# A change to a kernel

A Trainium2 kernel in raw Bass. Each change is traced through the code before it is run; then its result is given, and at the end why.

## The inputs

From the reference program:

~~~python
kernel_name = 'mk_xattn_seq_d2_seqx_r4_954af4'
~~~

The reference program's inputs, by name, type and shape:

~~~text
x: float32 [16, 256, 512]
ctx_2048: float32 [16, 256, 512]
mask_1x1xSxS2_fc1: float32 [1, 1, 256, 256]
mask_Bx1xSxS2_ff1: float32 [16, 1, 256, 256]
L0_xattn_ln1_s: float32 [512]
L0_xattn_ln1_b: float32 [512]
L0_xattn_w_qkv: float32 [512, 1536]
L0_xattn_b_qkv: float32 [1536]
L0_xattn_w_ao: float32 [512, 512]
L0_xattn_b_ao: float32 [512]
L0_xattn_ln2_s: float32 [512]
L0_xattn_ln2_b: float32 [512]
L0_xattn_w_q: float32 [512, 512]
L0_xattn_b_q: float32 [512]
L0_xattn_w_kv: float32 [512, 1024]
L0_xattn_b_kv: float32 [1024]
L0_xattn_w_co: float32 [512, 512]
L0_xattn_b_co: float32 [512]
L0_xattn_ln3_s: float32 [512]
L0_xattn_ln3_b: float32 [512]
L0_xattn_w1: float32 [512, 2048]
L0_xattn_b1: float32 [2048]
L0_xattn_w2: float32 [2048, 512]
L0_xattn_b2: float32 [512]
L1_xattn_ln1_w: float32 [512]
L1_xattn_ln1_b: float32 [512]
L1_xattn_ln2_w: float32 [512]
L1_xattn_ln2_b: float32 [512]
L1_xattn_maa_x: float32 [512]
L1_xattn_maa_w: float32 [512]
L1_xattn_maa_k: float32 [512]
L1_xattn_maa_v: float32 [512]
L1_xattn_maa_r: float32 [512]
L1_xattn_maa_g: float32 [512]
L1_xattn_maa_w1: float32 [512, 160]
L1_xattn_maa_w2: float32 [5, 32, 512]
L1_xattn_time_decay: float32 [512]
L1_xattn_decay_w1: float32 [512, 64]
L1_xattn_decay_w2: float32 [64, 512]
L1_xattn_faaaa: float32 [32, 16, 1]
L1_xattn_Wr: float32 [512, 512]
L1_xattn_Wk: float32 [512, 512]
L1_xattn_Wv: float32 [512, 512]
L1_xattn_Wg: float32 [512, 512]
L1_xattn_Wo: float32 [512, 512]
L1_xattn_gn_w: float32 [512]
L1_xattn_gn_b: float32 [512]
L1_xattn_fmaa_k: float32 [512]
L1_xattn_fmaa_r: float32 [512]
L1_xattn_fWk: float32 [512, 512]
L1_xattn_fWr: float32 [512, 512]
L1_xattn_fWv: float32 [512, 512]
~~~

## The kernel

This version passes the check below. Parts that the changes do not touch are left out, as marked.

~~~python
from contextlib import ExitStack
import numpy as np
from concourse import mybir
F32 = mybir.dt.float32
F32R = mybir.dt.float32r
ALU = mybir.AluOpType
ACT = mybir.ActivationFunctionType
AX = mybir.AxisListType.X
P = 128
B, T, C = 16, 256, 512
KC = C // P
TC = T // P
NH, HD = 16, 32
HPC = P // HD
# ... lines 15 to 20 left out
SCALE = float(HD) ** -0.5
# ... lines 22 to 32 left out
class Units:
    def __init__(self, uses):
        self.uses = uses
        self.at = {name: i for i, (name, _, _) in enumerate(uses)}
        self.per = {}
        self.order = {}
        for name, _, reader in uses:
# ... lines 40 to 52 left out
    def before(self, it, name):
        here = self.at[name]
        same = [u for u in self.uses if u[1] == self.unit(name)]
        k = same.index(self.uses[here])
# ... lines 57 to 63 left out
        nc.vector.bn_stats(stats[:, tc, :], x[:, tc, :])
    nc.vector.drain()
    for tc in range(TC):
        nc.vector.bn_aggr(mv[:, tc, :], stats[:, tc, :])
    nc.vector.drain()
    return nc.vector.tensor_scalar(ve[:, :], mv[:, :, 1], EPS, None, ALU.add)
def layernorm_apply(nc, x, mv, rstd, xhat):
    for tc in range(TC):
        last = nc.vector.tensor_scalar(xhat[:, tc, :], x[:, tc, :], mv[:, tc, 0:1], rstd[:, tc:tc + 1],
                                       ALU.subtract, ALU.mult)
    return last
def flat_parts(x):
    return x[:, :, :].rearrange("p c n -> p (c n)")
def attentions(nc, d, w, dsem):
    tag = "a_"
    LN_S, LN_B = ("ln1_s", "ln2_s"), ("ln1_b", "ln2_b")
    B_Q, B_K, B_V = ("b_q", "b_qx"), ("b_k", "b_kx"), ("b_v", "b_vx")
    SELF, CROSS = 0, 1
    LT = 3
    FILLS = {0: ["q3"], 1: ["k2"], 2: ["k3"], 3: ["ctx2"], 4: ["ctx3", "v0"], 5: ["v1"], 6: ["out0", "encT0"], 7: ["lnT0", "lnT1"], 8: ["encT1"], 9: ["out1", "q0"], 10: ["k0"], 11: ["ctx0", "q1"], 12: ["k1"], 13: ["q2"], 14: ["ctx1"]}
    AT = {"xb": 1, "root": 4, "stats": 4, "apply": 6}
    SPLIT_AT = {"q": (2, 3, 7, 8), "k": (2, 3, 4, 5), "v": (10, 11, 12, 13), "o": (12, 13, 14, 15)}
    PART = {"attn": ("k2", "q3", "k3", "v0", "v1", "ctx0", "ctx1"), "lag": ("ctx2", "ctx3", "out0", "out1"),
            "front": ("encT0", "encT1", "lnT0", "lnT1", "q0", "k0", "q1", "k1", "q2")}
    PART_OF = {name: part for part, names in PART.items() for name in names}
    SHIFT = {"attn": 0, "lag": -1, "front": 1}
    units = Units([(name, i % 4, "act" if name in ("lnT0", "lnT1", "v0", "v1") else "dve")
                   for i, name in enumerate(name for n in range(NH) for name in FILLS.get(n, []))])
    with ExitStack() as ctx:
        def sb(name, *shape, dtype=F32):
            return ctx.enter_context(nc.sbuf_tensor(tag + name, list(shape), dtype))
        def split(name, *shape):
            return sb(name + "_high", *shape, dtype=F32R), sb(name + "_low", *shape, dtype=F32R)
        def sem(name):
            return ctx.enter_context(nc.semaphore(tag + name))
        x_in = w["x_in"]
        xb = w["x_out"]
        lnT = sb("lnT", P, KC, T)
        ln_parts = split("ln", P, KC, T)
        enc = sb("enc", P, TC, C)
        src_parts = (ln_parts, split("enc", P, KC, T))
        parts_qk = sb("parts_qk", P, 2, 4, 2, T, dtype=F32R)
        HIGH, LOW = {"q": 1, "k": 2}, {"q": 0, "k": 3}
        SLOTS = (slice(1, 3), slice(1, 4, 2), slice(0, 3, 2))
        stack = sb("stack", 3 * HD, 2, HPC, KC, T, dtype=F32R)
        v = sb("v", P, TC, C)
        ctx_parts = split("ctx", P, KC, T)
        weights = {n: [flat_parts(x)[:, i * KC * C:(i + 1) * KC * C].rearrange("p (c n) -> p c n", c=KC) for i in range(2)]
                   for n, x in zip("qk", w["w1_first"])}
        weights.update({n: split("w_" + n, P, KC, C) for n in ("v", "o")})
        mask_in = sb("mask_in", P, TC, T)
        mask = sb("mask", P, TC, T)
        mneg = sb("mneg", P, TC, T)
        t = sb("t", P, 2, TC, T)
        prob = sb("prob", P, 4, TC, T)
        probT = sb("probT", P, 2 * HPC, TC, T)
        raw = sb("raw", P, 3, 2, C)
        stage = {"q": prob[:, :, :, :].rearrange("p c s t -> p c (s t)"),
                 "k": probT[:, 0:KC, :, :].rearrange("p c s t -> p c (s t)"),
                 "v": probT[:, KC:2 * KC, :, :].rearrange("p c s t -> p c (s t)"),
                 "o": raw[:, 0:2, :, :].rearrange("p a c n -> p (a c) n")}
        HALVES = [(name, i) for name in "kqvo" for i in range(2)]
        tmin = sb("tmin", P, NH, TC)
        psums = sb("psums", P, NH, TC)
        rsums = sb("rsums", P, NH, TC)
        stats = sb("stats", P, TC, 6)
        mv = sb("mv", P, TC, 2)
        ve = sb("ve", P, TC)
        rstd = sb("rstd", P, TC)
        row_out = sb("row_out", P, 2, C)
        ps = ctx.enter_context(nc.psum_tensor(tag + "ps", [P, 4, 512], F32))
        ps_s = ctx.enter_context(nc.psum_tensor(tag + "ps_s", [P, 2, TC, T], F32))
        ps_t = ctx.enter_context(nc.psum_tensor(tag + "ps_t", [P, 2, TC, T], F32))
        row_loaded, x_loaded, xb_loaded = sem("row_loaded"), sem("x_loaded"), sem("xb_loaded")
        enc_loaded, mask_loaded, out_stored = sem("enc_loaded"), sem("mask_loaded"), sem("out_stored")
        mask_released = sem("mask_released")
        filled = sem("filled")
        emptied = {"act": sem("emptied_act"), "dve": sem("emptied_dve")}
        stats_ready, rstd_ready, xhat_ready = sem("stats_ready"), sem("rstd_ready"), sem("xhat_ready")
        xb_ready, out_ready = sem("xb_ready"), sem("out_ready")
        weight_loaded, half_loaded = {n: sem("loaded_" + n) for n in weights}, [sem(f"half_loaded_{i}") for i in range(3)]
        weight_high, weight_split = sem("weight_high"), {n: sem("split_" + n) for n in weights}
        high_ready, ln_split, qk_split = sem("high_ready"), sem("ln_split"), sem("qk_split")
        stacked = [sem(f"stacked_{g}") for g in range(HPC)]
        s_filled, t_ready = sem("s_filled"), sem("t_ready")
        exp_done, rsum_ready, prob_ready = sem("exp_done"), sem("rsum_ready"), sem("prob_ready")
        pt_filled, pt_copied = sem("pt_filled"), sem("pt_copied")
        w1_loaded, w1_high = [sem(f"w1_loaded_{c}") for c in range(KC)], sem("w1_high")
        x_d, x2_d, x3_d, enc_d = [d[n].rearrange("b (c p) n -> b p c n", p=P) for n in ("x", "x2", "x3", "ctx_2048")]
        mask_d = d["mask_cross"].rearrange("b o (c p) n -> b p (o c) n", p=P)
        self_d = d["mask_self"].rearrange("a o (c p) n -> p (a o c) n", p=P)
        weights_d = {"q": ((d["w_qkv"], 0), (d["w_q"], 0)), "k": ((d["w_qkv"], 1), (d["w_kv"], 0)),
                     "v": ((d["w_qkv"], 2), (d["w_kv"], 1)), "o": ((d["w_ao"], 0), (d["w_co"], 0))}
        def head(k, h):
            return k * NH + (h + 1)
        def behind(k, n, lag):
            return (k, n - lag) if n >= lag else (k - 1, n - lag + NH)
        def first(k):
            return isinstance(k, int) and k == 0
        def normed(k, parts):
            return "front" in parts or isinstance(k, int) and k == 2 * B - 1
        def present(name, parts):
            return PART_OF[name] in parts and not (name[:-1] == "encT" and parts["front"] == SELF)
        SPLIT = [name for n in range(NH) for name in FILLS.get(n, []) if name[:-1] in ("q", "k", "ctx", "encT")]
        QK = [name for name in SPLIT if name[0] in "qk"]
        LATE = len([name for name in QK if PART_OF[name] == "attn"])
        def high_done(k, name):
            return (k + 1) * len(SPLIT) + (SPLIT.index(name) + 1)
        def iterations(engine, body):
            body(-1, {"front": SELF})
            body(0, {"attn": SELF, "front": SELF})
            with engine.Fori(1, B - 1) as k:
                body(k, {"attn": SELF, "lag": SELF, "front": SELF})
            body(B - 1, {"attn": SELF, "lag": SELF, "front": CROSS})
            body(B, {"attn": CROSS, "lag": SELF, "front": CROSS})
            with engine.Fori(B + 1, 2 * B - 1) as k:
                body(k, {"attn": CROSS, "lag": CROSS, "front": CROSS})
            body(2 * B - 1, {"attn": CROSS, "lag": CROSS})
            body(2 * B, {"lag": CROSS})
        def quarter(name, c, phase):
            high, low = [x[:, c, :] for x in weights[name]]
            if phase == SELF:
                return high, low, stage[name][:, c, :]
            return high, low, raw[:, HALVES.index((name, c // 2)) % 3, c % 2, :]
        W1_AT = (4, 5, 6, 7, 8, 9, 10, 11)
        def w1_stage(c):
            return raw[:, c, :, :] if c < 3 else enc[:, :, :]
        def w1_eighths(k, n):
            for i in [W1_AT.index(n)] if isinstance(k, int) and k == 2 * B - 1 and n in W1_AT else []:
                high, low = [x[:, i // 2, i % 2 * C:i % 2 * C + C] for x in w["w1_first"]]
                yield i, high, low, w1_stage(i // 2)[:, i % 2, :]
        LAST_USE = {"q": (B, "q3"), "k": (B, "k3"), "v": (B, "v1"), "o": (B + 1, "out1")}
        def quarters_at(k, n, names):
            meet = {"q": B - 1, "k": B - 1, "v": B - 1, "o": B}
            return [(name, SPLIT_AT[name].index(n)) for name in names
                    if isinstance(k, int) and k == meet[name] and n in SPLIT_AT[name]]
        with nc.Block() as block:
            @block.sync
            def _(sp):
                def matrix(name, phase):
                    src, third = weights_d[name][phase]
                    return src.rearrange("(c p) n -> p c n", p=P)[:, :, third * C:(third + 1) * C]
                def load_weight(name):
                    sp.dma_start(stage[name], matrix(name, SELF)).then_inc(weight_loaded[name], 16)
                sp.sem_inc(out_stored, 16)
                sp.dma_start(x_in[:, :, :], x_d[0]).then_inc(x_loaded, 16)
                load_weight("q")
                sp.dma_start(w["ident"][:, :], d["ident"]).then_inc(dsem["ident"], 16)
                sp.dma_start(w["cols"][:, :], d["cols"]).then_inc(dsem["cols"], 16)
                load_weight("k")
                sp.dma_start(mask_in[:, :, :], self_d).then_inc(mask_loaded, 16)
                load_weight("v")
                load_weight("o")
# ... lines 217 to 235 stand in the diff
                    else:
                        sp.wait_ge(out_stored, 16 * (k - B) + 32)
                        src = x2_d[k - B]
                    sp.dma_start(buffer[:, :, :], src).then_inc(loaded, 16)
                def load_front(k, phase):
                    sp.wait_ge(filled, units.filled(k - 1, "lnT1"))
                    load_x(k, phase, x_in, x_loaded)
                    if phase == CROSS:
                        sp.wait_ge(filled, units.filled(k - 1, "encT1"))
                        sp.dma_start(enc[:, :, :], enc_d[k - B]).then_inc(enc_loaded, 16)
                def load_mask(k):
                    sp.wait_ge(mask_released, k - B + 1)
                    sp.dma_start(mask_in[:, :, :], mask_d[k - B]).then_inc(mask_loaded, 16)
                def load_xb(k, phase):
                    if not first(k):
                        sp.wait_ge(out_stored, 16 * k + 16)
                    load_x(k, phase, xb, xb_loaded)
                def store(k, phase):
                    sp.wait_ge(out_ready, k + 1)
                    dst = x2_d[k] if phase == SELF else x3_d[k - B]
                    done = dsem["x3_stored"] if isinstance(k, int) and k == 2 * B - 1 else out_stored
                    sp.dma_start(dst, xb[:, :, :]).then_inc(done, 16)
                def load_half(name, i):
                    at = HALVES.index((name, i))
                    if at < 3:
                        sp.wait_ge(weight_split["o"], KC)
                    else:
                        before, half = HALVES[at - 3]
# ... lines 264 to 283 stand in the diff
                load_mask(B)
# ... lines 285 to 307 stand in the diff
                    if c == 3:
                        sp.wait_ge(filled, units.filled(2 * B - 1, "encT1"))
                    sp.dma_start(w1_stage(c), d["w1"].rearrange("(c p) (h a n) -> p c h a n", p=P, h=2, a=2)[:, c, 0, :, :]
                                 ).then_inc(w1_loaded[c], 16)
                second_pair(2 * B - 1)
                store(2 * B - 2, CROSS)
                load_xb(2 * B - 1, CROSS)
                store(2 * B - 1, CROSS)
            @block.gpsimd
            def _(pool):
                nc.gpsimd.memset(w["neghalf"][:, :], -0.5)
                nc.gpsimd.drain()
                def split_quarter(name, c, phase):
                    high, low, whole = quarter(name, c, phase)
                    if phase == SELF:
                        pool.wait_ge(weight_loaded[name], 16)
                    else:
                        pool.wait_ge(filled, units.filled(*LAST_USE[name]))
                        at = HALVES.index((name, c // 2))
                        pool.wait_ge(half_loaded[at % 3], 16 * (at // 3) + 16)
                    nc.gpsimd.tensor_copy(high, whole)
                    nc.gpsimd.drain()
                    nc.gpsimd.tensor_tensor(low, whole, high, ALU.subtract).then_inc(weight_split[name], 1)
                def body(k, parts):
                    for n in range(NH):
                        if n == AT["xb"] and "lag" in parts:
                            pool.wait_ge(xb_loaded, 16 * k)
                            nc.gpsimd.tensor_tensor(xb[:, :, :], xb[:, :, :],
                                                    row_out[:, parts["lag"], :].unsqueeze(1).to_broadcast([P, TC, C]),
                                                    ALU.add).then_inc(xb_ready, 1)
                        kk, h = behind(k, n, 1)
                        if ("lag" if n < 1 else "attn") in parts:
                            pool.wait_ge(rsum_ready, head(kk, h))
                            nc.gpsimd.tensor_tensor(prob[:, h % 4, :, :], prob[:, h % 4, :, :],
                                                    rsums[:, h, :].unsqueeze(2).to_broadcast([P, TC, T]),
                                                    ALU.mult).then_inc(prob_ready, 1)
                        if n == AT["root"] and normed(k, parts):
                            pool.wait_ge(stats_ready, k + 2)
                            nc.gpsimd.tensor_tensor(rstd[:, :], ve[:, :], w["neghalf"][:, :],
                                                    ALU.pow).then_inc(rstd_ready, 1)
                        for name, c in quarters_at(k, n, ("q", "v", "o")):
                            split_quarter(name, c, CROSS)
                    if isinstance(k, int) and k == -1:
                        for name in ("k", "v", "o"):
                            for c in range(KC):
                                split_quarter(name, c, SELF)
                        pool.wait_ge(row_loaded, 32)
                iterations(pool, body)
            @block.scalar
            def _(act):
                act.wait_ge(dsem["cols"], 16)
                act.sem_inc(emptied["act"], units.per["act"])
                def high_quarter(name, c, phase):
                    high, low, whole = quarter(name, c, phase)
                    if phase == SELF:
                        act.wait_ge(weight_loaded[name], 16)
                    else:
                        act.wait_ge(filled, units.filled(*LAST_USE[name]))
                        at = HALVES.index((name, c // 2))
                        act.wait_ge(half_loaded[at % 3], 16 * (at // 3) + 16)
                    nc.scalar.copy(high, whole).then_inc(weight_high, 1)
                for c in range(KC):
                    high_quarter("q", c, SELF)
                def move(k, name, phase):
                    u = ps[:, units.unit(name), :]
                    two = u.rearrange("p (a n) -> p a n", a=2)
                    i = int(name[-1])
                    if name[:-1] == "encT":
                        act.wait_ge(filled, units.filled(k + 1, name))
                        nc.scalar.copy(src_parts[phase][0][:, 2 * i:2 * i + 2, :], two).then_inc(high_ready, 1)
                    elif name[:-1] == "lnT":
                        act.wait_ge(filled, units.filled(k + 1, name))
                        for a in range(2):
                            nc.scalar.activation(lnT[:, 2 * i + a, :], two[:, a, :], ACT.Identity,
                                                 bias=col(w["cols"], LN_B[phase], 2 * i + a),
                                                 scale=col(w["cols"], LN_S[phase], 2 * i + a))
                        nc.scalar.drain()
                        nc.scalar.copy(ln_parts[0][:, 2 * i:2 * i + 2, :],
                                       lnT[:, 2 * i:2 * i + 2, :]).then_inc(emptied["act"], 1)
                    elif name[0] == "v":
                        act.wait_ge(filled, units.filled(k + 1, name))
                        nc.scalar.copy(v[:, i, :], u).then_inc(emptied["act"], 1)
                    elif name[0] in "qk":
                        act.wait_ge(filled, units.filled(k + 1, name))
                        nc.scalar.activation(parts_qk[:, i // 2, HIGH[name[0]], i % 2, :], u[:, 0:T], ACT.Identity,
# ... lines 393 to 398 left out
                def body(k, parts):
                    for n in range(NH):
# ... lines 401 to 408 left out
                        if ("lag" if n < LT else "attn") in parts:
                            act.wait_ge(pt_filled, head(kk, h))
                            g = h // HPC
                            if not first(kk) or g >= 2:
                                act.wait_ge(filled, units.filled(kk + 1, f"ctx{(g + 2) % 4}"))
                            nc.scalar.copy(probT[:, h % (2 * HPC), :, :], ps_t[:, h % 2, :, :]).then_inc(pt_copied, 1)
# ... lines 415 to 424 left out
                        for i, high, _, whole in w1_eighths(k, n):
# ... lines 426 to 430 left out
            def _(dve):
# ... lines 432 to 443 left out
                def move(k, name, parts):
# ... lines 445 to 470 left out
                    else:
# ... lines 472 to 474 left out
                        else:
                            high, low = [parts_qk[:, i // 2, x[name[0]], i % 2, :] for x in (HIGH, LOW)]
# ... lines 477 to 479 left out
                        if name in QK:
# ... lines 481 to 503 left out
                            nc.vector.reciprocal(rsums[:, h, :], psums[:, h, :]).then_inc(rsum_ready, 1)
                        if n == AT["stats"] and normed(k, parts):
                            if "front" in parts:
                                dve.wait_ge(x_loaded, 16 * k + 32)
                            else:
                                dve.wait_ge(dsem["x_next"], 16)
                            layernorm_stats(nc, x_in, stats, mv, ve).then_inc(stats_ready, 1)
                        if n == AT["apply"] and normed(k, parts):
                            dve.wait_ge(rstd_ready, k + 2)
                            layernorm_apply(nc, x_in, mv, rstd, x_in).then_inc(xhat_ready, 1)
                            if isinstance(k, int) and k == -1:
                                for c in range(KC):
                                    low_quarter("q", c, SELF)
                        for name, c in quarters_at(k, n - 1, ("k",)):
                            low_quarter(name, c, CROSS)
                        for i, high, low, whole in w1_eighths(k, n - 1):
                            dve.wait_ge(w1_high, i + 1)
                            nc.vector.tensor_tensor(low, whole, high, ALU.subtract)
                        for name in FILLS.get(n - 1, []):
                            move(k, name, parts)
                    for name in FILLS.get(NH - 1, []):
                        move(k, name, parts)
                iterations(dve, body)
            @block.tensor
            def _(pe):
                pe.wait_ge(dsem["ident"], 16)
                def product(out, stationary, moving):
                    (sh, sl), (mh, ml) = stationary, moving
                    for c in range(KC):
                        nc.tensor.matmul(out, sh[:, c, :], mh[:, c, :], start=(c == 0), stop=False)
                        nc.tensor.matmul(out, sh[:, c, :], ml[:, c, :], start=False, stop=False)
                        op = nc.tensor.matmul(out, sl[:, c, :], mh[:, c, :], start=False, stop=(c == KC - 1))
                    return op
                def fill(k, name, phase):
                    u = ps[:, units.unit(name), :]
                    two = u.rearrange("p (a n) -> p a n", a=2)
                    what, i = name[:-1], int(name[-1])
                    if what in ("encT", "lnT"):
                        if what == "lnT":
                            pe.wait_ge(xhat_ready, k + 2)
                        else:
                            pe.wait_ge(enc_loaded, 16 * (k - B) + 32)
                        src = x_in if what == "lnT" else enc
                        for a in range(2):
                            for tc in range(TC):
                                op = nc.tensor.transpose(two[:, a, tc * P:(tc + 1) * P],
                                                         src[:, tc, (2 * i + a) * P:(2 * i + a + 1) * P],
                                                         w["ident"][:, :])
                    elif what in ("q", "k"):
                        if name == "q0":
                            pe.wait_ge(weight_split["q"], KC * (phase + 1))
                            pe.wait_ge(ln_split, 2 * k + 4)
                        if name == "k0":
                            pe.wait_ge(weight_split["k"], KC * (phase + 1))
                            if phase == CROSS:
                                pe.wait_ge(emptied["dve"], units.emptied(k + 1, "encT1"))
                        op = product(u[:, 0:T], [x[:, :, i * P:(i + 1) * P] for x in weights[what]],
                                     ln_parts if what == "q" else src_parts[phase])
                    elif what == "v":
                        if i == 0:
                            pe.wait_ge(weight_split["v"], KC * (phase + 1))
                        op = product(u, [x[:, :, i * P:(i + 1) * P] for x in src_parts[phase]], weights["v"])
                    elif what == "out":
                        if i == 0:
                            pe.wait_ge(weight_split["o"], KC * (phase + 1))
                            pe.wait_ge(emptied["dve"], units.emptied(k + 1, "ctx3"))
                        op = product(u, [x[:, :, i * P:(i + 1) * P] for x in ctx_parts], weights["o"])
                    else:
                        kk = k + SHIFT[PART_OF[name]]
                        if i == 0:
                            pe.wait_ge(emptied["act"], units.emptied(k + 1, "v1"))
                        pe.wait_ge(pt_copied, head(kk, HPC * i + HPC - 1))
                        for kc in range(TC):
                            for g in range(HPC):
                                h = HPC * i + g
                                op = nc.tensor.matmul(u[HD * g:HD * (g + 1), 0:T], v[:, kc, h * HD:(h + 1) * HD],
                                                      probT[:, h % (2 * HPC), kc, :],
                                                      start=(kc == 0), stop=(kc == TC - 1))
                    op.then_inc(filled, 1)
                def body(k, parts):
# ... lines 584 to 591 stand in the diff
                                op = nc.tensor.matmul(ps_s[:, n % 2, tc, :], stack[:, 0, g, m, tc * P:(tc + 1) * P],
                                                      stack[:, 1, g, m, :], start=True, stop=True)
                            op.then_inc(s_filled, 1)
                        kk, h = behind(k, n, LT)
                        if ("lag" if n < LT else "attn") in parts:
                            pe.wait_ge(prob_ready, head(kk, h))
                            if not first(kk) or h >= 2:
                                pe.wait_ge(pt_copied, head(kk, h - 2))
                            for kc in range(TC):
                                for tc in range(TC):
                                    op = nc.tensor.transpose(ps_t[:, h % 2, kc, tc * P:(tc + 1) * P],
                                                             prob[:, h % 4, tc, kc * P:(kc + 1) * P], w["ident"][:, :])
                            op.then_inc(pt_filled, 1)
                        for name in FILLS.get(n, []):
                            reader, value = units.before(k + 1, name)
                            if present(name, parts):
                                pe.wait_ge(emptied[reader], value)
                                fill(k, name, parts[PART_OF[name]])
                            else:
                                nc.tensor.drain()
                                pe.wait_ge(emptied[reader], value)
                                pe.sem_inc(filled, 1)
                iterations(pe, body)
def phase_b(nc, d, w, dsem):
    with ExitStack() as ctx:
        def sb(name, *shape, dtype=F32):
            return ctx.enter_context(nc.sbuf_tensor("b_" + name, list(shape), dtype))
        def split(name, *shape):
            return sb(name + "_high", *shape, dtype=F32R), sb(name + "_low", *shape, dtype=F32R)
        def sem(name):
            return ctx.enter_context(nc.semaphore("b_" + name))
        NU = FC // 2
        units = Units([(f"up{i}", i % 6, "act") for i in range(NU)] +
                      [("down0", 6, "dve"), ("lnT0", 2, "act"), ("lnT1", 3, "act"), ("down1", 7, "dve")])
        x_in = w["x_in"]
        xb = sb("xb", P, TC, C)
        x4 = w["x_out"]
        shared = sb("shared", P, 6, C * TC)
        lnT = shared[:, 0, :].rearrange("p (c n) -> p c n", c=KC)
        h, hh = [shared[:, i:i + 2, :].rearrange("p s (u a n) -> p (s u) a n", u=2, a=2) for i in (1, 3)]
        act2 = shared[:, 5, :].rearrange("p (u a n) -> p u a n", u=2, a=2)
        ln_parts = split("ln", P, KC, T)
        act_parts = split("act", P, FC, T)
        HALF = FF // 2
        w1_parts, w2_parts = (w["w1_first"], split("w1", P, KC, HALF)), split("w2", P, FC, C)
        stats = sb("stats", P, TC, 6)
        mv = sb("mv", P, TC, 2)
        ve = sb("ve", P, TC)
        rstd = sb("rstd", P, TC)
        row_b2 = sb("row_b2", P, C)
        ps = ctx.enter_context(nc.psum_tensor("b_ps", [P, 8, 512], F32))
        row_loaded, x_loaded, x4_stored = sem("row_loaded"), sem("x_loaded"), sem("x4_stored")
        weights_loaded = [sem(f"weights_loaded_{i}") for i in range(KC + FC // 2)]
        weight_high, weight_split, ln_split = sem("weight_high"), sem("weight_split"), sem("ln_split")
        filled = sem("filled")
        emptied = {"act": sem("emptied_act"), "dve": sem("emptied_dve")}
        stats_ready, rstd_ready, xhat_ready = sem("stats_ready"), sem("rstd_ready"), sem("xhat_ready")
        xb_ready, x4_ready = sem("xb_ready"), sem("x4_ready")
        inner_ready, tanh_ready, gelu_ready = sem("inner_ready"), sem("tanh_ready"), sem("gelu_ready")
        gelu_high, gelu_split = sem("gelu_high"), sem("gelu_split")
        x_d = d["x3"].rearrange("b (c p) n -> b p c n", p=P)
        x4_d = d["x4"].rearrange("b (c p) n -> b p c n", p=P)
        w1_d, w2_d = [d[n].rearrange("(c p) n -> p c n", p=P) for n in ("w1", "w2")]
        pieces = [(w1_d[:, c, HALF:FF], [x[:, c, :] for x in w1_parts[1]]) for c in range(KC)]
        pieces += [(w2_d[:, 2 * i:2 * i + 2, :],
                    [x[:, 2 * i:2 * i + 2, :].rearrange("p c n -> p (c n)") for x in w2_parts])
                   for i in range(FC // 2)]
        W1, W2 = range(KC), range(KC, KC + FC // 2)
        def stage(i):
            if i in W1:
                return shared[:, 1 + i, :]
            return [flat_parts(xb), flat_parts(x_in), shared[:, 0, :], flat_parts(x4)][i % 4]
        def first(it):
            return isinstance(it, int) and it == 0
        def before_first(it):
            return isinstance(it, int) and it < 0
        with nc.Block() as block:
            @block.sync
            def _(sp):
                sp.sem_inc(x4_stored, 16)
                sp.sem_inc(x_loaded, 16)
                for i, (src, _) in enumerate(pieces):
# ... lines 674 to 685 left out
                sp.dma_start(row_b2[:, :], d["rows"][ROWS.index("b2")].partition_broadcast(P)).then_inc(row_loaded, 16)
# ... lines 687 to 699 left out
            def _(pool):
# ... lines 701 to 716 left out
            def _(act):
# ... lines 718 to 769 left out
            def _(dve):
# ... lines 771 to 832 left out
            def _(pe):
# ... lines 834 to 889 left out
def phase_c(nc, d, out, w, dsem):
    MIX = ("w", "k", "r", "v", "g")
    SLOT = {"k": 0, "w": 1, "v": 0, "r": 1, "g": 2}
    MIX_0 = ("k", "w", "r", "v", "g")
    FILLS = {0: (["mw0", "mk0"], ["mw1", "mk1"]), 1: (["g0"], ["y0", "y1"]), 2: (["g1", "dec1"], []), 3: (["k0"], ["k1", "mr0", "mv0"]), 4: ([], ["zT0", "zT1"]), 5: (["mr1", "mv1"], ["o0"]), 6: (["o1"], ["r0"]), 7: ([], ["r1", "mg0", "dec20"]), 8: ([], ["bonus0", "bonus1", "xcT0", "xcT1"]), 9: (["mg1", "dec21"], ["v0"]), 10: ([], ["v1"]), 11: (["kk0"], ["rr0", "kk1"]), 12: ([], ["rr1"]), 13: (["xaT0", "xaT1"], []), 14: (["kv0"], ["kv1"]), 15: ([], ["t"])}
    FILLS_0 = {0: ([], ["Xt"]), 1: (["g0"], ["mw0", "mk0"]), 2: (["mw1", "mk1"], ["g1"]), 3: ([], ["dec1", "k0"]), 4: ([], ["k1"]), 5: ([], ["mr0", "mv0"]), 6: (["mr1", "mv1"], []), 7: ([], ["r0"]), 8: ([], ["r1"]), 9: (["y0", "y1"], ["v0"]), 10: (["bonus0"], ["bonus1", "mg0", "dec20"]), 11: (["v1"], ["mg1", "dec21"]), 12: (["zT1", "o0", "o1"], ["xcT0", "xcT1", "kk0", "rr0", "kk1", "rr1"]), 13: (["xaT0", "xaT1"], []), 14: (["kv0"], ["kv1"]), 15: ([], ["t"])}
# ... lines 896 to 900 left out
    PART_OF = {"g0": "wkv", "g1": "wkv", "xaT0": "norm", "xaT1": "norm", "t": "t", "Xt": "t"}
# ... lines 902 to 912 left out
    for u in (units, units_0):
        assert [(n, u.unit(n), u.order[n]) for n, _, _ in u.uses[-len(TAIL):]] == [(n, units.unit(n), units.order[n]) for n in TAIL]
# ... lines 915 to 922 left out
    with ExitStack() as ctx:
        def sb(name, *shape, dtype=F32):
            return ctx.enter_context(nc.sbuf_tensor("c_" + name, list(shape), dtype))
        def sem(name):
            return ctx.enter_context(nc.semaphore("c_" + name))
# ... lines 928 to 996 left out
        def pair(x, i):
# ... lines 998 to 1012 left out
        PASSED_BY = [n for n, _, _ in units.uses[:units.at["xaT0"]]]
# ... lines 1014 to 1028 left out
        with nc.Block() as block:
            @block.sync
            def _(sp):
# ... lines 1032 to 1099 left out
            def _(pool):
# ... lines 1101 to 1109 left out
                def inverse_deviation(name, count):
                    _, mv, ve, rstd, shift = norm[name]
# ... lines 1112 to 1132 left out
                def back(k, n, other):
# ... lines 1134 to 1146 left out
                    for at, x, done in ((AT["add_k"], xk2, 1), (AT["add_r"], xr2, 2)):
                        if n == at:
                            pool.wait_ge(scaled2, 2 * k - 2 + done)
# ... lines 1150 to 1186 left out
            def _(act):
# ... lines 1188 to 1218 left out
                def normalise(name, src, dst):
                    _, _, _, rstd, shift = norm[name]
# ... lines 1221 to 1230 left out
                def move(k, name, par):
# ... lines 1232 to 1236 left out
                    done = emptied["act"]
                    if what == "g":
                        if i == 0 and not before(k, 1):
                            act.wait_ge(g_used, k)
                        nc.scalar.activation(pair(g2T[:, par, :, :], i), channels(k, name), ACT.Tanh,
                                             scale=0.5).then_inc(th_ready, 1)
                    elif what == "xaT":
# ... lines 1244 to 1248 left out
                        affine(k, name, xaT, 1, "rln1_w", "rln1_b").then_inc(done, 1)
                    elif what == "t":
# ... lines 1251 to 1256 left out
                        op.then_inc(done, 1)
                    elif name == "dec1":
                        nc.scalar.activation(decT[DD:2 * DD, :], unit(k, name)[DD:2 * DD, 0:T], ACT.Tanh).then_inc(done, 1)
                    elif what == "dec2":
# ... lines 1261 to 1265 left out
                        op.then_inc(done, 1)
# ... lines 1267 to 1269 left out
                    elif what == "k":
                        nc.scalar.copy(pair(kT[:, other, :, :], i), channels(k, name)).then_inc(done, 1)
                    elif what == "r":
                        if i == 0 and not before(k, 1):
                            act.wait_ge(z_ready, k * RS)
                        nc.scalar.copy(pair(rT[:, other, :, :], i), channels(k, name)).then_inc(done, 1)
                    elif what == "bonus":
                        nc.scalar.copy(pair(bonusT[:, other, :, :], i), channels(k, name)).then_inc(done, 1)
                    elif what == "v":
                        nc.scalar.copy(pair(vhl[:, other, 0, :, :], i)[:, :, 1:T], channels(k, name)[:, :, 0:T - 1]).then_inc(vh_ready, 1)
                    elif what == "y":
                        nc.scalar.copy(by_token(yc)[:, i, :], unit(k, name))
                        nc.scalar.activation(by_token(sq)[:, i, :], unit(k, name), ACT.Square, scale=0.25).then_inc(done, 1)
# ... lines 1283 to 1285 left out
                    elif what == "zT":
                        affine(k, name, zT, 0, "gn_w", "gn_b").then_inc(done, 1)
                    elif what == "xcT":
# ... lines 1289 to 1291 left out
                        affine(k, name, xcT, 1, "rln2_w", "rln2_b").then_inc(done, 1)
                    elif what == "kk":
# ... lines 1294 to 1298 left out
                        nc.scalar.activation(pair(kkT, i), channels(k, name), ACT.Relu).then_inc(done, 1)
                        nc.scalar.drain()
                        nc.scalar.activation(pair(kkT, i), pair(kkT, i), ACT.Square).then_inc(kk_ready, 1)
                    elif what == "rr":
                        if i == 0 and not after_front(k):
                            act.wait_ge(v_stacked, 32 * k + 64)
                        nc.scalar.activation(by_token(rrt)[:, i, :], unit(k, name), ACT.Tanh, scale=0.5).then_inc(done, 1)
# ... lines 1306 to 1353 left out
            def _(dve):
                dve.sem_inc(emptied["dve"], units.per["dve"] + len([n for n in PASSED_BY if reader_of(n) == "dve"]))
                def bias_rows(names, count):
                    dve.wait_ge(bias_filled, count)
                    for name in names:
                        row, place = MIX_AT[name]
                        src = (flat(acc) if place < 2 else flat(pair(vb, 0)))[row + DM:row + DM + 1, place % 2 * C:place % 2 * C + C]
# ... lines 1361 to 1369 left out
                def begin_norm(name, src, tc):
                    stats, mv, ve, _, shift = norm[name]
# ... lines 1372 to 1380 left out
                def read(k, name, par):
                    other = 1 - par
                    what, i = name[:-1], int(name[-1])
                    u, done = channels(k, name), emptied["dve"]
                    if what in ("mw", "mk", "mr", "mv", "mg"):
                        dve.wait_ge(filled, table_of(k).filled(k + 2, name))
                        slot = SLOT[what[1]]
                        nc.vector.tensor_tensor(pair(xmix[:, slot, :, :], i), u, pair(sx, i), ALU.mult).then_inc(done, 1)
# ... lines 1389 to 1393 left out
                    elif what == "g":
                        to = g2T[:, par, :, :]
                        dve.wait_ge(th_ready, 2 * k + (1 + i))
                        nc.vector.scalar_tensor_tensor(pair(to, i), pair(to, i), 1.0, u, ALU.add, ALU.mult).then_inc(done, 1)
                    elif what == "v":
                        dve.wait_ge(vh_ready, 2 * k + (3 + i))
                        dve.wait_ge(emptied["act"], table_of(k).emptied(k + 2, "bonus1"))
                        nc.vector.tensor_tensor(pair(vlow, i)[:, :, 1:T].bitcast(F32R), u[:, :, 0:T - 1],
                                                    pair(vhl[:, other, 0, :, :], i)[:, :, 1:T], ALU.subtract)
                        nc.vector.tensor_tensor(pair(bonusT[:, other, :, :], i), u, pair(bonusT[:, other, :, :], i),
                                                ALU.mult).then_inc(done, 1)
                        nc.vector.drain()
                        dve.sem_inc(vl_ready, 1)
                    elif what == "o":
# ... lines 1408 to 1410 left out
                        nc.vector.scalar_tensor_tensor(x5[:, i, :], unit(k, name), 0.5, x5[:, i, :], ALU.mult,
                                                       ALU.add).then_inc(done, 1)
                        nc.vector.drain()
                        begin_norm("ln2", x5, i)
                    else:
# ... lines 1416 to 1418 left out
                        nc.vector.scalar_tensor_tensor(by_token(rrt)[:, i, :], by_token(rrt)[:, i, :], 1.0, unit(k, name),
                                                       ALU.add, ALU.mult).then_inc(done, 1)
# ... lines 1421 to 1476 left out
                def recur(k, n, i, par):
# ... lines 1478 to 1480 left out
                    x = pair(vb, i)
                    dve.wait_ge(vb_filled, half(k, n, i))
                    nc.vector.tensor_tensor(x[:, :, 1:T], pair(kT[:, par, :, :], i)[:, :, 0:T - 1], x[:, :, 1:T], ALU.mult)
# ... lines 1484 to 1487 left out
                    nc.vector.tensor_tensor_scan(flat(pair(S[:, n % 4, :, :], i)), flat(pair(wT[:, par, :, :], i)), flat(x),
# ... lines 1489 to 1526 left out
            def _(pe):
                pe.sem_inc(filled, len(PASSED_BY))
                def bias_rows(names):
                    for name in names:
                        row, place = MIX_AT[name]
                        to = (flat(acc) if place < 2 else flat(pair(vb, 0)))[row + DM:row + DM + 1, place % 2 * C:place % 2 * C + C]
# ... lines 1533 to 1570 left out
                def fill(k, name, other):
                    what, i = (name[:-1], int(name[-1])) if name not in ("t", "Xt") else ("t", 0)
                    u = channels(k, name)
                    if what in ("g", "k", "r", "v"):
                        m = MIX.index(what)
                        at = (MIX_0 if before(k, 0) else MIX).index(what)
# ... lines 1577 to 1590 left out
                    elif name == "dec1":
                        pe.wait_ge(xj_ready, NMIX * k + (NMIX + (MIX_0 if before(k, 0) else MIX).index("w") + 1))
# ... lines 1593 to 1666 left out
                def broadcast_v(k, n, i, par):
# ... lines 1668 to 1673 left out
                    nc.tensor.matmul(pair(vb, i), spread[:, place, :], pair(vhl[:, par, slab, :, :], i),
                                     start=True, stop=True).then_inc(vb_filled, 1)
                def sum_states(k, j):
# ... lines 1677 to 1679 left out
                    for n in (j, j + 1):
                        for i in range(2):
                            tile, o = (n + 2 * i) % 4, n // 4
                            op = nc.tensor.matmul(pair(acc, i)[32 * tile:32 * tile + 32, :, :],
                                                  gather[:, 24 - 8 * o:56 - 8 * o], pair(S[:, n % 4, :, :], i),
# ... lines 1685 to 1709 left out
def build_program(nc, d, out):
    with ExitStack() as ctx:
# ... lines 1712 to 1716 left out
        dsem = {n: ctx.enter_context(nc.semaphore("loaded_" + n)) for n in ("ident", "cols", "x_next", "x3_stored", "x4_stored")}
# ... lines 1718 to 1725 left out
def kernel(**inputs):
# ... lines 1727 to 1745 left out
    mix2 = np.stack(mix2, axis=1)
    head, chan, j = np.arange(P) // RS, np.arange(P) % RS, np.arange(RS)
    same = (head[:, None] == head[None, :]).astype(np.float32)
    arrays = {
        "x": g["x"], "ctx_2048": state, "mask_self": g["mask_1x1xSxS2_fc1"], "mask_cross": g["mask_Bx1xSxS2_ff1"],
        "cols": np.concatenate([vectors[n].reshape(k, P).T for n, k in COLUMNS], axis=1),
        "rows": np.stack([spread[n] for n in ROWS]).reshape(len(ROWS), 1, C)[:, 0],
# ... lines 1753 to 1775 left out
~~~

## The check

Each version is built for the chip and then run in the instruction-level simulator with its race detector on. The run must end, and the outputs must be finite and agree with the reference within bounds. A version can fail by a data race, a semaphore race, a deadlock, NaN or inf, wrong values, a read of memory that it has not written, or a refusal by the build. The simulator fills memory that was never written with NaN and refuses most reads of bytes that still belong to an earlier tile.

## Change 1, to the kernel above

~~~diff
--- before.py
+++ after.py
@@ -217,19 +217,17 @@
                 for i, name in enumerate(("b_ao", "b_co")):
                     sp.dma_start(row_out[:, i, :], d["rows"][ROWS.index(name)].partition_broadcast(P)
                                  ).then_inc(row_loaded, 16)
-                def stack_up(split, pair):
+                def stack_up(split, pair, chunks):
                     sp.wait_ge(qk_split, split)
                     for g in range(HPC):
                         for slot, pick in enumerate(SLOTS):
                             sp.dma_start(
-                                stack[slot * HD:(slot + 1) * HD, :, g, 2 * pair:2 * pair + 2, :]
-                                .rearrange("p s i t -> p s (i t)").bitcast(F32),
-                                parts_qk[g * HD:(g + 1) * HD, pair, pick, :, :]
-                                .rearrange("p s i t -> p s (i t)").bitcast(F32)).then_inc(stacked[g], 16)
-                def first_pair(k):
-                    stack_up((k + 1) * 2 * KC + (QK.index("k1") + 1 - LATE - 2 * KC), 0)
+                                stack[slot * HD:(slot + 1) * HD, :, g, 2 * pair:2 * pair + 2, :][:, :, chunks, :].bitcast(F32),
+                                parts_qk[g * HD:(g + 1) * HD, pair, pick, chunks, :].bitcast(F32)).then_inc(stacked[g], 16)
+                def first_pair(k, i):
+                    stack_up((k + 1) * 2 * KC + (QK.index(f"k{i}") + 1 - LATE - 2 * KC), 0, slice(i, i + 1))
                 def second_pair(k):
-                    stack_up((k + 1) * 2 * KC, 1)
+                    stack_up((k + 1) * 2 * KC, 1, slice(0, 2))
                 def load_x(k, phase, buffer, loaded):
                     if phase == SELF:
                         src = x_d[k]
@@ -264,20 +262,23 @@
                         sp.wait_ge(weight_split[before], KC + 2 * half + 2)
                     sp.dma_start(raw[:, at % 3, :, :], matrix(name, CROSS)[:, 2 * i:2 * i + 2, :]
                                  ).then_inc(half_loaded[at % 3], 16)
-                first_pair(0)
+                first_pair(0, 0)
+                first_pair(0, 1)
                 load_front(1, SELF)
                 second_pair(0)
                 load_xb(0, SELF)
                 load_half("k", 0)
                 load_half("k", 1)
                 load_half("q", 0)
-                first_pair(1)
+                first_pair(1, 0)
+                first_pair(1, 1)
                 with sp.Fori(1, B - 1) as k:
                     load_front(k + 1, SELF)
                     second_pair(k)
                     store(k - 1, SELF)
+                    first_pair(k + 1, 0)
                     load_xb(k, SELF)
-                    first_pair(k + 1)
+                    first_pair(k + 1, 1)
                 load_front(B, CROSS)
                 second_pair(B - 1)
                 load_half("q", 1)
@@ -285,23 +286,26 @@
                 load_half("v", 0)
                 load_half("v", 1)
                 store(B - 2, SELF)
+                first_pair(B, 0)
                 load_xb(B - 1, SELF)
-                first_pair(B)
+                first_pair(B, 1)
                 load_half("o", 0)
                 load_half("o", 1)
                 load_front(B + 1, CROSS)
                 second_pair(B)
                 load_mask(B + 1)
                 store(B - 1, SELF)
+                first_pair(B + 1, 0)
                 load_xb(B, CROSS)
-                first_pair(B + 1)
+                first_pair(B + 1, 1)
                 with sp.Fori(B + 1, 2 * B - 1) as k:
                     load_front(k + 1, CROSS)
                     second_pair(k)
                     load_mask(k + 1)
                     store(k - 1, CROSS)
+                    first_pair(k + 1, 0)
                     load_xb(k, CROSS)
-                    first_pair(k + 1)
+                    first_pair(k + 1, 1)
                 sp.wait_ge(filled, units.filled(2 * B - 1, "lnT1"))
                 sp.dma_start(x_in[:, :, :], x3_d[0]).then_inc(dsem["x_next"], 16)
                 for c in range(KC):
@@ -584,8 +588,8 @@
                     for n in range(NH):
                         if "attn" in parts:
                             m, g = n // HPC, n % HPC
-                            if m % 2 == 0:
-                                pe.wait_ge(stacked[g], 16 * 3 * (k * 2 + (m // 2 + 1)))
+                            if m < 3:
+                                pe.wait_ge(stacked[g], 16 * 3 * (k * 3 + (m + 1)))
                             if not first(k) or n >= 2:
                                 pe.wait_ge(t_ready, head(k, n - 2))
                             for tc in range(TC):
~~~

### Trace

1. The diff, in order.
 - `stack_up` gains `chunks`. It touches `stack`, `parts_qk` and `stacked[g]`, and the DMA operands lose their rearrange.
 - `first_pair(k, i)` moves chunk `i` only, with a `qk_split` threshold taken from `k0` or `k1`. `second_pair` passes `slice(0, 2)`.
 - SP order: `first_pair(0, 0)`/`(0, 1)` and `(1, 0)`/`(1, 1)` sit back to back. In both Fori loops and around B, `first_pair(.., 0)` goes before `load_xb` and `first_pair(.., 1)` after it.
 - PE: the wait on `stacked[g]` is made for m = 0, 1, 2 with value 48*(3k+m+1). It was made for m = 0, 2 with 48*(2k+m//2+1).

2. Shapes. `stack` is [96, 2, 4, 4, 256]. `stack[slot*32:.., :, g, 2*pair:2*pair+2, :]` is [32, 2, 2, 256], and `[:, :, chunks, :]` makes it [32, 2, 1, 256] or [32, 2, 2, 256]. `parts_qk[g*32:.., pair, pick, chunks, :]` takes two entries of the size-4 dim (each of the three SLOTS picks two: 1,2; 1,3; 0,2), so it gives the same shape. Partitions come from dim 0 alone on both sides, and the last dim is contiguous. Both sides are bitcast to the equally wide F32. The operands agree and stay within bounds.

3. Are the thresholds on `qk_split` right? Following FILLS, QK = q3, k2, k3, q0, k0, q1, k1, q2, which is 8 names, and LATE = 3. Body -1 has only front, so it adds q0, k0, q1, k1, q2 = 5.
 - `first_pair(0, 0)` waits 8 + (4+1-11) = 2, which is q0, k0.
 - `first_pair(0, 1)` waits 8 + (6+1-11) = 4, which is q0, k0, q1, k1.
 - `second_pair(0)` waits 8 = 5 + q3, k2, k3.
 - For k = 5 these are 42, 44 and 48, and 5 + 8*5 = 45 stands after body 4, so 42 and 44 are its k0 and k1.
 The values fit. The increment itself is in left-out lines under `if name in QK:`.

4. Are the totals on `stacked[g]` right? Each `stack_up` adds three DMAs of 16 to each g, so 48. There are three calls per k. For k = 0 PE waits 48, 96, 144. For k = 5 it waits 768, 816, 864. For k = 2B-1 = 31 it waits 4512, 4560, 4608, and 32*3*48 = 4608. m = 3 (n = 12 to 15) uses the second pair's other chunk, already covered by the m = 2 wait. The counts match, so no wait starves.

5. Does the SP reorder deadlock? In the loop, `first_pair(k + 1, 0)` waits for k0, filled by PE at n = 10 of body k. `load_xb(k)` now follows it. Its data is needed at n = 1 of body k+1, where Pool waits `xb_loaded` 16*(k+1). Nothing before n = 10 of body k needs that load, and `store(k - 1, SELF)` stays ahead of the new wait. At B-1, all the halves issued before `store(B - 2, SELF)` keep their place. At B, `load_mask(B + 1)` also stays before the new wait. No cycle appears.

6. Is `stack` chunk 0 overwritten while PE reads it? The new `first_pair(k + 1, 0)` needs k0 of body k, whose product PE issues at n = 10. PE matmuls complete in program order, and heads n = 0 to 7, the readers of chunks 0 and 1, precede it. `filled` is attached to the last matmul of k0. The overwrite follows those reads.

7. Can `parts_qk` chunk 0 be overwritten under its DMA? In body k the q0 fill is at n = 9, after PE has made its m = 0 and m = 1 waits for each g. The m = 1 wait is for 48*(3k+2). Whether that value proves the first two groups landed depends on what else may add to the semaphore, which the next steps examine.

8. Which increments can meet the m = 0 wait? Take k = 0, g = 0. SP issues three DMAs for chunk 0 after `qk_split` >= 2, then three for chunk 1 after >= 4, all `.then_inc(stacked[g], 16)`. SP never waits for the first three to complete. PE's first wait on any `stacked` is at body 0, n = 0, because `"attn" in parts` is false in body -1. k1 is filled at n = 12 of body -1, before PE reaches that wait. So both groups may be in flight when PE waits `stacked[0]` >= 48, with 96 on the way. Partial completions of chunk 1's DMAs can supply some of the 48 while a chunk 0 DMA is outstanding.

9. Does the queue order save it? The Trainium skill, in its DMA: Bandwidth & Descriptors page, says completion is not FIFO per issuing engine. It also says that two DMAs in flight sharing one semaphore let a threshold pass before the earlier has landed, with a remedy of one semaphore per in-flight slot. Issuing both groups from SP therefore does not order their increments. Within one group of three the shared semaphore is harmless, since the wait asks for the whole sum of what is issued.

10. Did the version before have the same ambiguity? Its m = 0 waits were at n = 0 to 3, for 48*(2k+1), with `first_pair` a single group of all three DMAs. `second_pair(k)` needs k3, which DVE moves in its iteration n = 3 via `FILLS.get(n - 1, [])`. The lines before that move are partly left out, so whether DVE first waits for head 3's scores cannot be read. If it does, `second_pair` comes only after PE's wait on `stacked[3]`. For g = 0 to 2 the k3 fill at n = 2 already follows PE's waits. `first_pair(k + 1)` came after k1 at n = 12, past the m = 2 waits at n = 8 to 11. So each earlier total was consumed before the next group was issued, bar the hidden detail for g = 3. The change removes exactly that separation.

11. Is the m = 1 wait clean, as step 7 needs? It runs at n = 4 to 7 for 48*(3k+2). `second_pair(k)` may issue once k3 is split, and k3 is filled at n = 2, so nothing requires PE's m = 1 waits to come first. The second pair's 48 can mix with chunk 1's 48. This is a second ambiguous wait, and step 7's protection is weakened with it.

12. Do steady trips differ? For k = 5, chunk 0 and chunk 1 of batch 5 are both issued in body 4, around `load_xb(4)`. That call waits `out_stored`, not `stacked`. The m = 0 wait for 768 faces increments reaching 816. The fault recurs each trip.

13. Ranking. Shapes, thresholds, totals, overwrite order of `stack` and the SP order all close. What remains is `pe.wait_ge(stacked[g], 16 * 3 * (k * 3 + (m + 1)))`, which increments of a later group of DMAs can meet, first at body 0, n = 0. The consequence would be PE reading stale or unwritten `stack`, but the ambiguous wait itself is what a race detector meets first. Some of the kernel's other overlapping loads (`w1_loaded` per c, `half_loaded` in three) use separate semaphores, consistent with this rule. The forecast is a semaphore race, with some chance that the detector credits one queue's order.

Verdict before the run: it fails with a semaphore race (chance of passing: 10 in 100).

### Result

The version failed with a semaphore race.

~~~text
SemaphoreRace: SP (I-77) increments semaphore 135:a_stacked_0 from 48 to 64 and is not ordered after PE (I-3647)'s wait for it >= 48, which can be met by SP (I-64) (incremented it to 16), SP (I-65) (incremented it to 32), SP (I-66) (incremented it to 48) and also by SP (I-65) (incremented it to 32), SP (I-66) (incremented it to 48) and this update: on hardware the wait may pass after either.
~~~

## Trying a fix

Step 8 found this: I-64 to I-66 are chunk 0's DMAs on `a_stacked_0`, I-77 is chunk 1's first, and PE's I-3647 waits for 48. Step 11's m = 1 mixture is the same slip. Each group needs its own semaphore, counting 48 per batch.

~~~diff
--- before.py
+++ after.py
@@ -145,5 +145,5 @@
         weight_high, weight_split = sem("weight_high"), {n: sem("split_" + n) for n in weights}
         high_ready, ln_split, qk_split = sem("high_ready"), sem("ln_split"), sem("qk_split")
-        stacked = [sem(f"stacked_{g}") for g in range(HPC)]
+        stacked = [[sem(f"stacked_{j}_{g}") for g in range(HPC)] for j in range(3)]
         s_filled, t_ready = sem("s_filled"), sem("t_ready")
         exp_done, rsum_ready, prob_ready = sem("exp_done"), sem("rsum_ready"), sem("prob_ready")
@@ -224,5 +224,5 @@
                             sp.dma_start(
                                 stack[slot * HD:(slot + 1) * HD, :, g, 2 * pair:2 * pair + 2, :][:, :, chunks, :].bitcast(F32),
-                                parts_qk[g * HD:(g + 1) * HD, pair, pick, chunks, :].bitcast(F32)).then_inc(stacked[g], 16)
+                                parts_qk[g * HD:(g + 1) * HD, pair, pick, chunks, :].bitcast(F32)).then_inc(stacked[2 * pair + chunks.start][g], 16)
                 def first_pair(k, i):
                     stack_up((k + 1) * 2 * KC + (QK.index(f"k{i}") + 1 - LATE - 2 * KC), 0, slice(i, i + 1))
@@ -590,5 +590,5 @@
                             m, g = n // HPC, n % HPC
                             if m < 3:
-                                pe.wait_ge(stacked[g], 16 * 3 * (k * 3 + (m + 1)))
+                                pe.wait_ge(stacked[m][g], 16 * 3 * (k + 1))
                             if not first(k) or n >= 2:
                                 pe.wait_ge(t_ready, head(k, n - 2))
~~~

Each wait now needs all 48 of its own group. The next batch's increments follow k0 at n = 10, k1 at n = 12 and k3 in the next body, all after PE's matching waits. Those waits also precede the refills of `parts_qk`. Eight more semaphores should fit, since `a_stacked_0` is number 135 of the 256 on the core, of which some are reserved. A left-out use of `stacked` or a race hidden by the first is the remaining risk. Chance of passing: 88 in 100.

The patched version passed the check.

The run confirms that one semaphore per group closes the reported race and that the count of 48 per batch starves no wait; the patched version was not run on a chip. The patch cures the fault: each group's wait now counts only its own DMAs, and the early chunk 0 load stays. It costs eight semaphores. The same lines separate the counts of the m = 1 and m = 2 waits, though no run tested them alone.

## Why change 1 failed

Where a wait counts DMA increments, an increment that it did not count is safe only when it is ordered after that wait or after the increments the wait counted. The DMA page of the Trainium skill, cited in step 9, denies the second order. Before the change the first held, apart from step 10's open g = 3; the change lets chunk 1's group be issued before PE's m = 0 wait, so neither holds there. A chip could therefore let PE read `stack` before chunk 0 has landed; not run.

The trace in hindsight. The forecast of the trace was right. Step 8 decided it, and step 9 supplied the rule. The result settles step 13's doubt whether the detector credits one queue's order: for these increments it does not. Step 11's second ambiguity, chunk 1 against the second pair, is not named by the message and partly rests on left-out DVE lines; the patched version removes it with a set of semaphores per group. Step 10 also left g = 3 open for the same reason. The trace did not consider a third possible mixing: chunk 0 of k + 1 needs k0, filled at n = 10, while PE's m = 2 wait on `stacked[3]` is at n = 11. DVE moves k0 in its iteration n = 11, and whether it first waits for head 11's scores lies in left-out lines, so this mixing cannot be confirmed. Separate semaphores exclude it either way.

To carry over. When one group of DMAs on a counting semaphore is split so that the second part may be issued before the consumer's wait for the first, check that something orders the later increments after that wait or after the increments it counts, or that each group has its own semaphore; a correct total and a single issuing queue do not suffice.
